# A change to a kernel

A Trainium2 kernel in raw Bass. Each change is traced through the code before it is run; then its result is given, and at the end why.

## The inputs

From the reference program:

~~~python
kernel_name = 'mk_cond_seq_d2_seqx_r8_16bda9'
~~~

The reference program's inputs, by name, type and shape:

~~~text
x: float32 [4, 256, 256]
cond_2048: float32 [4, 256]
pos_BxS: int32 [4, 256]
mask_1x1xSxS_ff0: float32 [1, 1, 256, 256]
mask_Bx1xSxS_bf1: bool [4, 1, 256, 256]
L0_cond_Wqkv: float32 [768, 256]
L0_cond_q_bias: float32 [256]
L0_cond_v_bias: float32 [256]
L0_cond_scale_mul_log: float32 [1, 16, 1, 1]
L0_cond_Wproj: float32 [256, 256]
L0_cond_bproj: float32 [256]
L0_cond_Wada: float32 [1536, 256]
L0_cond_bada: float32 [1536]
L0_cond_Wfc1: float32 [1024, 256]
L0_cond_bfc1: float32 [1024]
L0_cond_Wfc2: float32 [256, 1024]
L0_cond_bfc2: float32 [256]
L1_cond_norm_w: float32 [256, 256]
L1_cond_qkv_w: float32 [768, 256]
L1_cond_scale: float32 [4]
L1_cond_out_w: float32 [256, 256]
~~~

## The kernel

This version passes the check below. Parts that the changes do not touch are left out, as marked.

~~~python
from contextlib import ExitStack
import numpy as np
import concourse.bass as bass
from concourse import mybir
F32 = mybir.dt.float32
F32R = mybir.dt.float32r
BF16 = mybir.dt.bfloat16
I32 = mybir.dt.int32
ALU = mybir.AluOpType
ACT = mybir.ActivationFunctionType
AX = mybir.AxisListType
P = 128
B, L, C = 4, 256, 256
NT = B * L // P
TB = L // P
FC = C // P
H0, D0 = 16, C // 16
PAIRS = H0 // 2
SLOT = 64
H1, D1 = 4, C // 4
HID = 4 * C
HC = HID // P
# ... lines 23 to 27 left out
RING = 3
# ... lines 29 to 37 stand in the diff
    kind, b = stage.rstrip("0123456789"), stage[-1]
# ... lines 39 to 47 stand in the diff
        return [((w, t, u), "act") for t in tiles for w in ("qT", "kT") for u in range(2)]
    if kind in ("M", "MX", "X"):
# ... lines 50 to 63 left out
        return [(("aT", b), "dve"), (("pj", b), "dve")]
# ... lines 65 to 71 stand in the diff
        return [(("xT", 2, b), "act")] + [(("qk1", t), "act") for t in tiles] + [(("v1", b), "act")]
    if kind == "Rb":
        return [((w, t), "act") for t in tiles for w in ("q1T", "k1T0", "k1T1")]
    if kind in ("N", "NY", "Y"):
# ... lines 76 to 89 left out
        self.number, self.emptied = {}, {}
# ... lines 91 to 97 left out
        self.keys = list(self.number)
def positions(order, kinds):
    out = {}
    for stage in order:
        kind = stage.rstrip("0123456789")
        if kind in kinds:
            out[(kinds.index(kind), int(stage[-1]))] = len(out)
    return out
# ... lines 106 to 112 stand in the diff
        def sem(name):
            return ctx.enter_context(nc.semaphore(name))
        xs = sb("xs", [P, NT, C])
        x2 = sb("x2", [P, NT, C])
        wqkv_hi, wqkv_lo = (sb(n, [P, FC, 3 * C], F32R) for n in ("wqkv_hi", "wqkv_lo"))
        wp_hi, wp_lo = (sb(n, [P, FC, C], F32R) for n in ("wp_hi", "wp_lo"))
        wo_hi, wo_lo = (sb(n, [P, FC, C], F32R) for n in ("wo_hi", "wo_lo"))
# ... lines 120 to 126 stand in the diff
        ps = sb("ps", [P, 4, 2, TB, L])
# ... lines 128 to 132 left out
        o_raw = sb("o_raw", [P, 2, 2 * L])
        o_tok = sb("o_tok", [P, TB, C])
        at_hi, at_lo = (sb(n, [P, FC, L], F32R) for n in ("at_hi", "at_lo"))
        row = sb("row", [P, R_END])
        col = sb("col", [P, 24])
        rope_sb = sb("rope_sb", [P, TB, 2, D1 // 2])
        bias_sb = sb("bias_sb", [P, TB, L])
# ... lines 140 to 143 left out
        sel = sb("sel", [P, H1, P], F32R)
        silu = sb("silu", [P, 3, FC * B])
# ... lines 146 to 153 stand in the diff
        rstd = sb("rstd", [P, 3, B, TB])
# ... lines 155 to 160 stand in the diff
        sh1 = sb("sh1", [P, TB, 2 * H1])
# ... lines 162 to 164 left out
        cnt = sb("cnt", [P, 1])
        flag = sb("flag", [1, 1], I32)
        term = stage_a[:, 2048:2048 + C]
        wnorm_sb = gam[:, 0, :].rearrange("p (f n) -> p f n", f=FC)
        mask_u8 = o_tok[:, :, :].rearrange("p t n -> p (t n)").bitcast(mybir.dt.uint8)\
            .rearrange("p (b t k) -> p b t k", b=B, t=TB)
        sel_f = o_raw[:, 1, :].rearrange("p (h n) -> p h n", h=H1)
        srep = ps[:, 0].rearrange("p a b n -> p (a b n)").rearrange("p (c n) -> p c n", n=P)
# ... lines 173 to 180 stand in the diff
        w2_lo = kstk[:, 1, 8:16, :]
        gelu_u = ps[:, 0].rearrange("p a b n -> p (a b n)").rearrange("p (s n) -> p s n", s=2)
# ... lines 183 to 196 stand in the diff
        kzero_ready = sem("k_stack_zeros_ready")
        const_ready = sem("const_ready")
        ring_full = sem("ring_full")
        ring_dve, ring_act = sem("ring_emptied_by_vector"), sem("ring_emptied_by_scalar")
        silu_exp, silu_ready, srep_ready = sem("silu_exp"), sem("silu_ready"), sem("srep_ready")
        sml_min = sem("scale_mul_log_clamped")
        mod_ready = sem("mod_ready")
        scales_ready = sem("scales_ready")
        flag_ready = sem("flag_ready")
        w_hi, w_lo_d, w_lo_p = sem("weights_hi"), sem("weights_lo_vector"), sem("weights_lo_pool")
        xb_ready = sem("x_bias_ready")
# ... lines 208 to 221 stand in the diff
        sq_u, z_ready, t_ready, h_ready, h_hi_ready, h_lo_ready = (
            sem(n) for n in ("gelu_square", "gelu_poly", "gelu_tanh", "gelu_out", "h_hi_ready",
                             "h_lo_ready"))
        s_out = sem("out_stored")
        dve_step, pool_step = sem("vector_step"), sem("pool_step")
        block = ctx.enter_context(nc.Block())
        def full(key):
            return ring_full, ring_plan.number[key] + 1
        def emptied(key):
            engine, value = ring_plan.emptied[key]
            return (ring_dve if engine == "dve" else ring_act), value
        def bank(key):
            return ring[:, ring_plan.number[key] % RING, :]
# ... lines 235 to 237 left out
        def stepper(eng, s):
            count = [0]
            def step(ins):
                count[0] += 1
                ins.then_inc(s, 1)
                eng.wait_ge(s, count[0])
# ... lines 244 to 250 stand in the diff
            def load_x(b):
                sp.dma_start(xs[:, TB * b:TB * b + TB, :], x_v[:, TB * b:TB * b + TB, :])\
# ... lines 253 to 273 stand in the diff
            sp.wait_ge(w_lo_d, 2)
            sp.dma_start(stage_b[:, :].rearrange("p (f n) -> p f n", f=HC),
                         wfc2.rearrange("(f p) n -> p f n", p=P)).then_inc(s_w2, 16)
# ... lines 277 to 299 left out
        def _(pool):
# ... lines 301 to 305 left out
            step(g.memset(ident[:, :], 0.0))
            step(g.affine_select(out=ident[:, :], in_=ident[:, :], compare_op=ALU.not_equal, fill=1.0, base=0,
# ... lines 308 to 315 stand in the diff
            g.memset(shs1[:, :].bitcast(F32), 0.0)
            for j in range(2):
                step(g.affine_select(out=sel_f, in_=sel_f, compare_op=ALU.not_equal,
                                     fill=1.0, base=-H1 * j, pattern=[[-1, H1], [0, P]],
                                     channel_multiplier=1))
            g.tensor_copy(sel[:, :, :], sel_f).then_inc(const_ready, 1)
            def rstd_of(kind, b):
# ... lines 323 to 328 stand in the diff
                if kind == "G":
                    pool.wait_ge(s_mask, 16)
                    g.tensor_scalar(mask_add[:, :, :, :], mask_u8, -1.0, -NEG, ALU.add, ALU.mult)\
                     .then_inc(mask_ready, 1)
                if kind == "Pa":
                    rstd_of(0, b)
                    for t in range(TB * b, TB * b + TB):
                        pool.wait_ge(*emptied(("qk", t)))
                        if t >= TB:
                            pool.wait_ge(stk_hi, t - TB + 1)
# ... lines 339 to 353 stand in the diff
                    pool.wait_ge(xh_ready, norm_no[(0, b)] + 1)
# ... lines 355 to 369 left out
                if kind == "Wb":
# ... lines 371 to 377 left out
                    g.tensor_tensor(wo_lo[:, :, :], stage_b[:, 0:FC * C].rearrange("p (f n) -> p f n", f=FC),
                                    wo_hi[:, :, :], ALU.subtract).then_inc(w_lo_p, 1)
                if kind == "F":
# ... lines 381 to 390 stand in the diff
                    for t in range(TB * b, TB * b + TB):
                        pool.wait_ge(*emptied(("qk1", t)))
                        if t >= TB:
                            pool.wait_ge(stk1_hi, t - TB + 1)
# ... lines 395 to 408 stand in the diff
                            pool.wait_ge(w_hi, 5)
                            pool.wait_ge(w_lo_p, 3)
                        if t >= TB:
                            pool.wait_ge(rope_done, t - TB + 1)
# ... lines 413 to 421 left out
        def _(act):
            a = nc.scalar
            def split_hi(s, amount, dst, src):
                act.wait_ge(s, amount)
                a.activation(dst, src, ACT.Copy).then_inc(w_hi, 1)
            def modulate(kind, b):
                key = ("xT", kind, b)
                n = norm_no[(kind, b)]
# ... lines 430 to 435 stand in the diff
                for f in range(FC):
                    if kind == 2:
                        ins = a.activation(xmt[:, f, :], src[:, f, :], ACT.Identity, bias=0.0,
                                           scale=mod[:, 8 + f, b:b + 1])
                    else:
                        ins = a.activation(xmt[:, f, :], src[:, f, :], ACT.Identity,
                                           bias=mod[:, 4 + 2 * kind + f, b:b + 1],
                                           scale=mod[:, 2 * kind + f, b:b + 1])
                ins.then_inc(ring_act, 1)
# ... lines 445 to 469 left out
            for stage in ORDER:
# ... lines 471 to 499 left out
                if kind == "Pb":
                    for t in range(TB * b, TB * b + TB):
# ... lines 502 to 508 stand in the diff
                        a.activation(s[:, H0:2 * H0, 32:48], q[:, H0:2 * H0], ACT.Copy).then_inc(stk_hi, 1)
                    for t in range(TB * b, TB * b + TB):
                        tok = slice((t % TB) * P, (t % TB) * P + P)
# ... lines 512 to 544 left out
                if kind == "F":
# ... lines 546 to 559 left out
                    def gelu_mid(j):
                        n = (HC // 2) * b + j
                        act.wait_ge(z_ready, n + 1)
                        a.activation(gelu_z[:, n % 2, :], gelu_z[:, n % 2, :], ACT.Tanh, scale=GELU_C * GELU_A)\
# ... lines 564 to 577 stand in the diff
                        a.activation(s[:, H1:2 * H1, D1:2 * D1], r[:, H1:2 * H1], ACT.Copy).then_inc(stk1_hi, 1)
                    for t in range(TB * b, TB * b + TB):
                        tok = slice((t % TB) * P, (t % TB) * P + P)
# ... lines 581 to 611 left out
        def _(pe):
            mm = nc.tensor.matmul
            bias_flag = [None]
            def claim(key):
                before = previous_in_bank(key)
                if before is not None:
                    pe.wait_ge(*emptied(before))
                return bank(key)
            def three(dst, lhs, rhs, start, stop):
                mm(dst, lhs[0], rhs[0], start=start, stop=False)
                mm(dst, lhs[0], rhs[1], start=False, stop=False)
                return mm(dst, lhs[1], rhs[0], start=False, stop=stop)
# ... lines 624 to 629 stand in the diff
                dst = claim(key)
                pe.wait_ge(xh_ready, norm_no[(kind, b)] + 1)
                transposes(dst, [xh[:, t, f * P:(f + 1) * P] for f in range(FC) for t in range(TB)])\
                    .then_inc(ring_full, 1)
# ... lines 634 to 725 left out
            def project(b, names, w, source):
# ... lines 727 to 732 left out
                for i in range(TB):
                    tok = slice(i * P, i * P + P)
                    for f in range(FC):
                        last = three(dst[:, i * C:(i + 1) * C], (at_hi[:, f, tok], at_lo[:, f, tok]),
                                     (w[0][:, f, :], w[1][:, f, :]), f == 0, f == FC - 1)
                last.then_inc(ring_full, 1)
            for stage in ORDER:
                kind, b = stage.rstrip("0123456789"), stage[-1]
# ... lines 741 to 754 stand in the diff
                                      col[:, f * B:(f + 1) * B], start=(f == 0), stop=(f == FC - 1))
                    last.then_inc(ring_full, 1)
# ... lines 757 to 763 stand in the diff
                        for f in range(FC):
                            last = mm(dst, srep[:, f * B + i, :], wada_sb[:, f, 0:2 * C], start=(f == 0), stop=(f == FC - 1))
                        last.then_inc(ring_full, 1)
# ... lines 767 to 771 left out
                if kind == "Pb":
                    if b == 0:
                        pe.wait_ge(const_ready, 2)
# ... lines 775 to 781 stand in the diff
                                transposes(dst, [flat[:, base + (4 * u + i) * P:base + (4 * u + i + 1) * P]
                                                 for i in range(4)]).then_inc(ring_full, 1)
# ... lines 784 to 797 left out
                if kind == "F":
# ... lines 799 to 801 left out
                    for j in range(HC // 2):
                        dst = claim(("f1", b, j))
                        for i in range(2):
                            c = slice((2 * j + i) * P, (2 * j + i + 1) * P)
                            for f in range(FC):
# ... lines 807 to 812 stand in the diff
                    dst = claim(("f2", b))
                    pe.wait_ge(h_lo_ready, (HC // 2) * (b + 1))
# ... lines 815 to 821 stand in the diff
                    norm_transposed(2, b)
# ... lines 823 to 825 left out
                if kind == "Rb":
                    for t in range(TB * b, TB * b + TB):
                        pe.wait_ge(stk1_hi, t + 1)
# ... lines 829 to 835 stand in the diff
                    if y is not None:
# ... lines 837 to 875 left out
                    if y is not None:
# ... lines 877 to 897 left out
                        transposes(dst, [o_raw[:, 1, i * P:(i + 1) * P] for i in range(4)]).then_inc(ring_full, 1)
# ... lines 899 to 901 left out
# ... lines 902 to 907 stand in the diff
                for i in range(TB):
                    step(v.bn_aggr(mv[:, kind, b, i, :], bnst[:, kind, b, i, :]))
                if kind < 2:
                    v.tensor_scalar(ve[:, kind, b, :], mv[:, kind, b, :, 1], LN_EPS, None, ALU.add).then_inc(stats_ready, 1)
# ... lines 912 to 915 left out
            def normalise(kind, b, src):
                n = norm_no[(kind, b)]
                dve.wait_ge(rstd_ready, stat_no[(kind, b)] + 1)
                if n >= 1:
                    dve.wait_ge(*full(("xT",) + norm_at[n - 1]))
                for i in range(TB):
                    mean = mv[:, kind, b, i, 0:1] if kind < 2 else zero_col[:, :]
                    ins = v.tensor_scalar(xh[:, i, :], src[:, TB * b + i, :], mean, rstd[:, kind, b, i:i + 1],
                                          ALU.subtract, ALU.mult)
                ins.then_inc(xh_ready, 1)
            def split_norm(kind, b):
                n = norm_no[(kind, b)]
                dve.wait_ge(*emptied(("xT", kind, b)))
                if n >= 2:
                    dve.wait_ge(*full(last_matmul_of_norm(*norm_at[n - 2])))
                step(v.tensor_copy(xm_hi[:, n % 2], xmt[:, :, :]))
                v.tensor_tensor(xm_lo[:, n % 2], xmt[:, :, :], xm_hi[:, n % 2], ALU.subtract).then_inc(xm_ready, 1)
# ... lines 933 to 975 left out
            def split_attention(key, n):
                dve.wait_ge(at_hi_ready, n + 1)
                v.tensor_tensor(at_lo[:, :, :], bank(key).rearrange("p (f n) -> p f n", f=FC), at_hi[:, :, :],
                                ALU.subtract).then_inc(ring_dve, 1)
            for stage in ORDER:
                kind, b = stage.rstrip("0123456789"), stage[-1]
# ... lines 982 to 992 stand in the diff
                    v.tensor_tensor(silu[:, 2, :], silu[:, 0, :], col[:, 0:FC * B], ALU.mult).then_inc(silu_ready, 1)
                    dve.wait_ge(silu_ready, 1)
                    v.tensor_copy(srep, silu[:, 2, :].unsqueeze(2).to_broadcast([P, FC * B, P]))\
# ... lines 996 to 1013 stand in the diff
                        dve.wait_ge(w_hi, n + 1)
# ... lines 1015 to 1020 stand in the diff
                         .then_inc(ring_dve, 1)
                if kind == "Pa":
# ... lines 1023 to 1033 left out
                    if b == 0:
                        dve.wait_ge(const_ready, 3)
                    for i in range(TB):
                        ins = v.tensor_tensor(vs[:, b % 3, i, :, 0:D0],
# ... lines 1038 to 1061 stand in the diff
                         .then_inc(stk_lo, 1)
# ... lines 1063 to 1080 left out
                if kind == "F":
# ... lines 1082 to 1088 left out
                    def gelu_out(j):
                        n = (HC // 2) * b + j
                        dve.wait_ge(t_ready, n + 1)
# ... lines 1092 to 1103 stand in the diff
                if kind == "E":
                    dve.wait_ge(*full(("f2", b)))
# ... lines 1106 to 1108 left out
                    v.scalar_tensor_tensor(x2[:, batch, :], bank(("f2", b)).rearrange("p (t n) -> p t n", t=TB), 0.5,
                                           gam2, ALU.mult, ALU.mult).then_inc(ring_dve, 1)
                    dve.wait_ge(*emptied(("f2", b)))
                    v.tensor_tensor(xs[:, batch, :], x2[:, batch, :], xs[:, batch, :], ALU.add).then_inc(x3_ready, 1)
                    dve.wait_ge(x3_ready, b + 1)
                    statistics(2, b, xs)
# ... lines 1115 to 1128 stand in the diff
                        bb = rope_b[:, t % 2, :].rearrange("p (g d) -> p g d", d=D1 // 2)
                        if t == 0:
                            dve.wait_ge(s_rope, 16)
# ... lines 1132 to 1137 left out
                        b4 = rope_b[:, t % 2, :].rearrange("p (h s d) -> p h s d", s=2, d=D1 // 2)
# ... lines 1139 to 1152 stand in the diff
                            ins = v.tensor_tensor(sr[:, 2 * H1:3 * H1, i * D1:(i + 1) * D1], r[:, H1:2 * H1],
                                                  s[:, H1:2 * H1, 0:D1], ALU.subtract)
                        ins.then_inc(stk1_lo, 1)
# ... lines 1156 to 1213 left out
    rows = np.concatenate([arr(L0_cond_q_bias), np.zeros(C, np.float32), arr(L0_cond_v_bias), arr(L0_cond_bproj),
                           arr(L0_cond_bfc2), arr(L0_cond_bada)[:2 * C], arr(L0_cond_scale_mul_log).reshape(-1),
                           arr(L1_cond_scale)])[None, :]
# ... lines 1217 to 1219 left out
    rope = np.stack([np.cos(theta), np.sin(theta)], axis=1).astype(np.float32)
# ... lines 1221 to 1237 left out
~~~

## The check

Each version is built for the chip and then run in the instruction-level simulator with its race detector on. The run must end, and the outputs must be finite and agree with the reference within bounds. A version can fail by a data race, a semaphore race, a deadlock, NaN or inf, wrong values, a read of memory that it has not written, or a refusal by the build. The simulator fills memory that was never written with NaN and refuses most reads of bytes that still belong to an earlier tile.

## Change 1, to the kernel above

~~~diff
--- before.py
+++ after.py
@@ -29,9 +29,9 @@
 R_QK, R_V, R_PF, R_GAM, R_SML, R_SC = 0, 512, 768, 1280, 1792, 1808
 R_END = 1812
 ORDER = ["A", "Wq", "Pa0", "G", "Pb0", "Pa1", "M0", "Pb1", "Pa2", "MX10", "Pb2", "J0", "Pa3", "MX21",
-         "Pb3", "J1", "MX32", "Wa", "J2", "X3", "Wb", "T0", "J3", "F0", "T1", "E0", "F1", "T2",
-         "E1", "F2", "T3", "E2", "F3", "Ra0", "E3", "Rb0", "Ra1", "N0", "Rb1", "Ra2",
-         "NY10", "Rb2", "O0", "Ra3", "NY21", "Rb3", "O1", "NY32", "O2", "Y3", "O3"]
+         "Pb3", "J1", "MX32", "Wa", "J2", "X3", "Wb", "T0", "J3", "F0", "F1", "E0", "F2", "E1", "F3",
+         "E2", "Ra0", "E3", "Rb0", "Ra1", "N0", "Rb1", "Ra2", "NY10", "Rb2", "O0", "Ra3", "NY21",
+         "Rb3", "O1", "NY32", "O2", "Y3", "O3"]
 def mx_units(m):
     return [(("mx", m, i // PAIRS, i % PAIRS), "dve") for i in range(TB * PAIRS)]
 def units_of(stage):
@@ -39,9 +39,9 @@
     b = int(b) if b.isdigit() else None
     tiles = [TB * b + i for i in range(TB)] if b is not None else []
     if kind == "A":
-        return [(("ada",), "dve"), (("flag",), "dve")]
+        return [(("ada",), "dve")]
     if kind == "G":
-        return [(("gam", i), "dve") for i in range(B)]
+        return [(("ada2",), "dve"), (("flag",), "dve")] + [(("gam", i), "dve") for i in range(B)]
     if kind == "Pa":
         return [(("xT", 0, b), "act")] + [(("qk", t), "dve") for t in tiles] + [(("v", b), "dve")]
     if kind == "Pb":
@@ -65,7 +65,8 @@
     if kind == "T":
         return [(("xT", 1, b), "act")]
     if kind == "F":
-        return [(("f1", b, j), "act") for j in range(HC // 2)]
+        out = [(("f1", b, j), "act") for j in range(HC // 2)]
+        return out[:1] + [(("xT", 1, b + 1), "act")] + out[1:] if b < B - 1 else out
     if kind == "E":
         return [(("f2", b), "dve")]
     if kind == "Ra":
@@ -106,7 +107,8 @@
 def build(nc, x, wqkv, wproj, wada, wfc1, wfc2, wnorm, wqkv1, wout1, cols, rows, rope, bias, mask, out):
     ring_plan = Ring(ORDER)
     stat_no = positions(ORDER, ["Pa", "J", "E"])
-    norm_no = positions(ORDER, ["Pa", "T", "Ra"])
+    norm_keys = [key[1:] for key in ring_plan.keys if key[0] == "xT"]
+    norm_no = {key: n for n, key in enumerate(norm_keys)}
     with ExitStack() as ctx:
         def sb(name, shape, dt=F32):
             return ctx.enter_context(nc.sbuf_tensor(name, shape, dt))
@@ -120,7 +122,7 @@
         stage_a = sb("stage_a", [P, FC * 6 * C])
         stage_b = sb("stage_b", [P, 2048])
         gam = sb("gam", [P, B, 2 * C])
-        stack = sb("stack", [P, TB, 2 * H0, SLOT])
+        stack = sb("stack", [P, TB, 2 * H0, SLOT], F32R)
         qstk = sb("qstk", [P, 2, PAIRS, L], F32R)
         kstk = sb("kstk", [P, 2, H0, L], F32R)
         vs = sb("vs", [P, 3, TB, H0, 32])
@@ -146,8 +148,8 @@
         mod = sb("mod", [P, 10, B])
         sm = sb("sm", [P, H0])
         sqs = sb("sqs", [P, 2 * H1])
-        half_neg = sb("half_neg", [P, 2 * H0])
-        half_pos = sb("half_pos", [P, 2 * H1])
+        half_neg = sb("half_neg", [P, TB])
+        half_pos = sb("half_pos", [P, H1])
         bnst = sb("bnst", [P, 3, B, TB, 6])
         mv = sb("mv", [P, 3, B, TB, 2])
         ve = sb("ve", [P, 3, B, TB])
@@ -155,6 +157,7 @@
         zero_col = sb("zero_col", [P, 1])
         ss = sb("ss", [P, TB, 2 * H0])
         rn = sb("rn", [P, TB, 2 * H0])
+        nt = sb("nt", [P, TB, 2 * H0])
         nm = sb("nm", [P, TB, 2, PAIRS])
         shp = sb("shp", [P, TB, 2, 2 * PAIRS])
         shs = sb("shs", [2 * 2 * PAIRS, L])
@@ -173,8 +176,9 @@
         wada_sb = stage_a[:, :].rearrange("p (f n) -> p f n", f=FC)
         rope_a = stage_a[:, 0:1024].rearrange("p (t n) -> p t n", t=2)
         rope_b = stage_a[:, 1024:2048].rearrange("p (t n) -> p t n", t=2)
-        h_hi = qstk[:, 0]
-        h_lo = qstk[:, 1]
+        stack_flat = stack[:, :, :, :].rearrange("p t h s -> p t (h s)")
+        h_hi = (qstk[:, 0], stack_flat[:, 0].rearrange("p (c n) -> p c n", c=HC))
+        h_lo = (qstk[:, 1], stack_flat[:, 1].rearrange("p (c n) -> p c n", c=HC))
         w1_hi = kstk[:, 0, 0:8, :].rearrange("p a b -> p (a b)").rearrange("p (f n) -> p f n", f=FC)
         w1_lo = kstk[:, 0, 8:16, :].rearrange("p a b -> p (a b)").rearrange("p (f n) -> p f n", f=FC)
         w2_hi = kstk[:, 1, 0:8, :]
@@ -183,14 +187,14 @@
         gelu_z = ps[:, 1].rearrange("p a b n -> p (a b n)").rearrange("p (s n) -> p s n", s=2)
         k1 = kstk[:, 0, :, :].rearrange("p (s w h) n -> p s w h n", s=2, w=2)
         q1 = kstk[:, 1, 0:8, :].rearrange("p (s h) n -> p s h n", s=2)
-        stk1 = stack[:, :, :, :].rearrange("p t h s -> p t (h s)")[:, :, 0:12 * P]\
+        stk1 = stack_flat[:, :, 0:12 * P]\
             .rearrange("p t (g n) -> p t g n", g=12)
         v1 = vs[:, :, :, :, :].rearrange("p s t h d -> p s t (h d)")[:, :, :, 0:C]
         psx = ctx.enter_context(nc.psum_tensor("psx", [P, 2, 2, TB, L], F32))
         ring = ctx.enter_context(nc.psum_tensor("ring", [P, RING, 512], F32))
         pv = ctx.enter_context(nc.psum_tensor("pv", [P, 512], F32))
-        s_col, s_row, s_bias, s_mask, s_rope, s_norm, s_wada, s_wq, s_wp, s_w1, s_w2, s_wq1, s_wo = (
-            sem(f"in_{n}") for n in ("col", "row", "bias", "mask", "rope", "norm", "wada", "wq", "wp",
+        s_col, s_row, s_bias, s_mask, s_rope, s_norm, s_wada, s_wada2, s_wq, s_wp, s_w1, s_w2, s_wq1, s_wo = (
+            sem(f"in_{n}") for n in ("col", "row", "bias", "mask", "rope", "norm", "wada", "wada_rest", "wq", "wp",
                                      "w1", "w2", "wq1", "wo"))
         s_x = [sem(f"in_x{b}") for b in range(B)]
         mask_ready = sem("mask_ready")
@@ -208,14 +212,14 @@
         x2_ready, x2b_ready, x3_ready = sem("x2_ready"), sem("x2_bias_ready"), sem("x3_ready")
         stats_ready, rstd_ready = sem("stats_ready"), sem("rstd_ready")
         xh_ready, xmt_ready, xm_ready = sem("xh_ready"), sem("xmt_ready"), sem("xm_ready")
-        sq_ready, ss_ready, rn_ready = sem("sq_ready"), sem("ss_ready"), sem("rn_ready")
+        sq_ready, seed_ready, rn_ready = sem("sq_ready"), sem("seed_ready"), sem("rn_ready")
         qn_ready, stk_hi, stk_lo = sem("qn_ready"), sem("stack_hi"), sem("stack_lo")
         stk_hi_first, stk1_hi_first = sem("stack_hi_first"), sem("stack1_hi_first")
         nm_ready, shp_ready, shift_in = sem("negmax_ready"), sem("shift_ready"), sem("shift_in")
         s_full, exp_done = sem("scores_full"), sem("exp_done")
         pv_full, pv_taken = sem("pv_full"), sem("pv_taken")
         at_hi_ready, at_ready = sem("at_hi_ready"), sem("at_ready")
-        sq1_ready, ss1_ready, rn1_ready = sem("sq1_ready"), sem("ss1_ready"), sem("rn1_ready")
+        sq1_ready, seed1_ready, rn1_ready = sem("sq1_ready"), sem("seed1_ready"), sem("rn1_ready")
         cos_done, rope_done = sem("cos_done"), sem("rope_done")
         stk1_hi, stk1_lo = sem("stack1_hi"), sem("stack1_lo")
         sh1_ready = sem("shift1_ready")
@@ -244,7 +248,7 @@
             return step
         def last_matmul_of_norm(kind, b):
             return [("v", b), ("f1", b, HC // 2 - 1), ("v1", b)][kind]
-        norm_at = {n: key for key, n in norm_no.items()}
+        norm_at = norm_keys
         @block.sync
         def _(sp):
             x_v = x.rearrange("(t p) c -> p t c", p=P)
@@ -253,21 +257,28 @@
                   .then_inc(s_x[b], 16)
             sp.dma_start(col[:, :], cols).then_inc(s_col, 16)
             load_x(0)
-            sp.dma_start(wada_sb, wada.rearrange("(f p) n -> p f n", p=P)).then_inc(s_wada, 16)
+            wada_v = wada.rearrange("(f p) n -> p f n", p=P)
+            def load_wada(a, b_, arrived):
+                sp.dma_start(wada_sb[:, :, a:b_], wada_v[:, :, a:b_]).then_inc(arrived, 16)
+            load_wada(2 * C, 3 * C, s_wada)
+            load_wada(4 * C, 5 * C, s_wada)
             sp.dma_start(stage_b[:, 0:FC * 3 * C].rearrange("p (f n) -> p f n", f=FC),
                          wqkv.rearrange("(f p) n -> p f n", p=P)).then_inc(s_wq, 16)
-            sp.dma_start(row[:, :], rows.to_broadcast([P, R_END]))\
-              .then_inc(s_row, 16)
+            sp.dma_start(row[:, :], rows.to_broadcast([P, R_END])).then_inc(s_row, 16)
+            load_wada(3 * C, 4 * C, s_wada2)
+            load_wada(5 * C, 6 * C, s_wada2)
+            load_wada(0, 2 * C, s_wada2)
+            sp.dma_start(wnorm_sb, wnorm.rearrange("(f p) n -> p f n", p=P)).then_inc(s_norm, 16)
+            load_x(1)
             sp.dma_start(stage_b[:, FC * 3 * C:FC * 4 * C].rearrange("p (f n) -> p f n", f=FC),
                          wproj.rearrange("(f p) n -> p f n", p=P)).then_inc(s_wp, 16)
-            for b in range(1, B):
-                load_x(b)
-            sp.dma_start(wnorm_sb, wnorm.rearrange("(f p) n -> p f n", p=P)).then_inc(s_norm, 16)
+            load_x(2)
+            load_x(3)
             sp.dma_start(bias_sb[:, :, :], bias.rearrange("(t p) k -> p t k", p=P)).then_inc(s_bias, 16)
             sp.dma_start(rope_sb[:, :, :, :], rope.rearrange("(t p) s d -> p t s d", p=P)).then_inc(s_rope, 16)
             sp.dma_start(mask_u8, mask.rearrange("b (t p) k -> p b t k", p=P)).then_inc(s_mask, 16)
             sp.wait_ge(*emptied(("gam", B - 1)))
-            sp.wait_ge(*emptied(("ada",)))
+            sp.wait_ge(*emptied(("ada2",)))
             sp.dma_start(stage_a[:, 0:FC * HID].rearrange("p (f n) -> p f n", f=FC),
                          wfc1.rearrange("(f p) n -> p f n", p=P)).then_inc(s_w1, 16)
             sp.wait_ge(w_hi, 2)
@@ -308,8 +319,8 @@
                                  pattern=[[-1, P]], channel_multiplier=1))
             g.tensor_copy(ident_b[:, :], ident[:, :])
             g.memset(ones[:, :], 1.0).then_inc(const_ready, 1)
-            step(g.memset(stack[:, :, :, 48:64], 0.0))
-            g.memset(stack[:, :, H0:2 * H0, 48:50], 1.0).then_inc(const_ready, 1)
+            step(g.memset(stack[:, :, :, 48:64].bitcast(F32), 0.0))
+            g.memset(stack[:, :, H0:2 * H0, 48:50].bitcast(F32), 1.0).then_inc(const_ready, 1)
             step(g.memset(vs[:, :, :, :, 16:32], 0.0))
             g.memset(vs[:, :, :, :, 16:17], 1.0).then_inc(const_ready, 1)
             step(g.memset(sel_f, 0.0))
@@ -323,6 +334,14 @@
                 pool.wait_ge(stats_ready, stat_no[(kind, b)] + 1)
                 g.tensor_tensor(rstd[:, kind, b, :], ve[:, kind, b, :], half_neg[:, 0:TB], ALU.pow)\
                  .then_inc(rstd_ready, 1)
+            def inverse_root(seeded, b, n):
+                pool.wait_ge(seeded, b + 1)
+                y, x_, t = rn[:, :, 0:n], ss[:, :, 0:n], nt[:, :, 0:n]
+                for _ in range(3):
+                    step(g.tensor_tensor(t, x_, y, ALU.mult))
+                    step(g.tensor_tensor(t, t, y, ALU.mult))
+                    step(g.tensor_scalar(t, t, -0.5, 1.5, ALU.mult, ALU.add))
+                    step(g.tensor_tensor(y, y, t, ALU.mult))
             for stage in ORDER:
                 kind, b = stage.rstrip("0123456789"), stage[-1]
                 b = int(b) if b.isdigit() else None
@@ -339,15 +358,11 @@
                             pool.wait_ge(stk_lo, t - TB + 1)
                         g.tensor_tensor(qn[:, t % TB, :], qk[:, t % TB, :], qk[:, t % TB, :], ALU.mult)\
                          .then_inc(sq_ready, 1)
-                    for t in range(TB * b, TB * b + TB):
-                        pool.wait_ge(ss_ready, t + 1)
-                        if t >= TB:
-                            pool.wait_ge(qn_ready, t - TB + 1)
-                        step(g.tensor_tensor(rn[:, t % TB, :], ss[:, t % TB, :], half_neg[:, :], ALU.pow))
-                        if t == 0:
-                            pool.wait_ge(scales_ready, 1)
-                        g.tensor_tensor(rn[:, t % TB, 0:H0], rn[:, t % TB, 0:H0], sm[:, :], ALU.mult)\
-                         .then_inc(rn_ready, 1)
+                    inverse_root(seed_ready, b, 2 * H0)
+                    if b == 0:
+                        pool.wait_ge(scales_ready, 1)
+                    g.tensor_tensor(rn[:, :, 0:H0], rn[:, :, 0:H0], sm[:, :].unsqueeze(1).to_broadcast([P, TB, H0]),
+                                    ALU.mult).then_inc(rn_ready, 1)
                 if kind == "J":
                     tiles = slice(TB * b, TB * b + TB)
                     pool.wait_ge(*emptied(("gam", b)))
@@ -381,10 +396,8 @@
                     for j in range(HC // 2):
                         n = (HC // 2) * b + j
                         pool.wait_ge(h_hi_ready, n + 1)
-                        if b >= 1:
-                            pool.wait_ge(*full(("f2", b - 1)))
-                        g.tensor_tensor(h_lo[:, 2 * j:2 * j + 2, :], gelu_u[:, n % 2, :].rearrange("p (a n) -> p a n", a=2),
-                                        h_hi[:, 2 * j:2 * j + 2, :], ALU.subtract).then_inc(h_lo_ready, 1)
+                        g.tensor_tensor(h_lo[b % 2][:, 2 * j:2 * j + 2, :], gelu_u[:, n % 2, :].rearrange("p (a n) -> p a n", a=2),
+                                        h_hi[b % 2][:, 2 * j:2 * j + 2, :], ALU.subtract).then_inc(h_lo_ready, 1)
                 if kind == "E":
                     rstd_of(2, b)
                 if kind == "Ra":
@@ -395,14 +408,9 @@
                             pool.wait_ge(stk1_lo, t - TB + 1)
                         g.tensor_tensor(qn[:, t % TB, :], qk[:, t % TB, :], qk[:, t % TB, :], ALU.mult)\
                          .then_inc(sq1_ready, 1)
-                    for t in range(TB * b, TB * b + TB):
-                        pool.wait_ge(ss1_ready, t + 1)
-                        if t >= TB:
-                            pool.wait_ge(rope_done, t - TB + 1)
-                        step(g.tensor_tensor(rn[:, t % TB, 0:2 * H1], ss[:, t % TB, 0:2 * H1],
-                                             half_neg[:, 0:2 * H1], ALU.pow))
-                        g.tensor_tensor(rn[:, t % TB, 0:2 * H1], rn[:, t % TB, 0:2 * H1], sqs[:, :], ALU.mult)\
-                         .then_inc(rn1_ready, 1)
+                    inverse_root(seed1_ready, b, 2 * H1)
+                    g.tensor_tensor(rn[:, :, 0:2 * H1], rn[:, :, 0:2 * H1],
+                                    sqs[:, :].unsqueeze(1).to_broadcast([P, TB, 2 * H1]), ALU.mult).then_inc(rn1_ready, 1)
                     for t in range(TB * b, TB * b + TB):
                         if t == 0:
                             pool.wait_ge(s_rope, 16)
@@ -430,6 +438,8 @@
                 act.wait_ge(*full(key))
                 if n == 0:
                     act.wait_ge(mod_ready, 1)
+                if kind == 1 and b == 0:
+                    act.wait_ge(mod_ready, 2)
                 if n >= 1:
                     act.wait_ge(xm_ready, n)
                 src = bank(key).rearrange("p (f n) -> p f n", f=FC)
@@ -502,7 +512,7 @@
                         act.wait_ge(qn_ready, t + 1)
                         if t >= TB:
                             act.wait_ge(*full(("kT", t - TB, 1)))
-                        s = stack[:, t % TB].bitcast(F32R)
+                        s = stack[:, t % TB]
                         q = qn[:, t % TB, :].rearrange("p (h d) -> p h d", d=D0)
                         a.activation(s[:, :, 0:16], q, ACT.Copy).then_inc(stk_hi_first, 1)
                         a.activation(s[:, 0:H0, 16:32], q[:, 0:H0], ACT.Copy)
@@ -564,14 +574,16 @@
                          .then_inc(t_ready, 1)
                     for j in range(HC // 2):
                         gelu_in(j)
+                        if j == 0 and b < B - 1:
+                            modulate(1, b + 1)
                         if j >= 1:
                             gelu_mid(j - 1)
                     gelu_mid(HC // 2 - 1)
                 if kind == "Rb":
                     for t in range(TB * b, TB * b + TB):
                         act.wait_ge(rope_done, t + 1)
-                        act.wait_ge(*full(("k1T1", t - TB) if t >= TB else ("kT", NT - 1, 1)))
-                        s = stk1[:, t % TB].bitcast(F32R)
+                        act.wait_ge(*full(("k1T1", t - TB) if t >= TB else ("f2", B - 1)))
+                        s = stk1[:, t % TB]
                         r = qn[:, t % TB, :].rearrange("p (h d) -> p h d", d=D1)
                         a.activation(s[:, 0:H1, 0:D1], r[:, 0:H1], ACT.Copy)
                         a.activation(s[:, H1:2 * H1, 0:D1], r[:, H1:2 * H1], ACT.Copy).then_inc(stk1_hi_first, 1)
@@ -624,6 +636,12 @@
             def transposes(dst, sources, idt=None):
                 for i, src in enumerate(sources):
                     last = nc.tensor.transpose(dst[:, i * P:(i + 1) * P], src, ident[:, :])
+                return last
+            def adaptive(dst, chunks):
+                for j in chunks:
+                    for f in range(FC):
+                        last = mm(dst[:, B * j:B * j + B], wada_sb[:, f, 2 * C + j * P:2 * C + (j + 1) * P],
+                                  silu[:, 2, f * B:(f + 1) * B], start=(f == 0), stop=(f == FC - 1))
                 return last
             def norm_transposed(kind, b):
                 key = ("xT", kind, b)
@@ -741,14 +759,14 @@
                 b = int(b) if b.isdigit() else None
                 if kind == "A":
                     pe.wait_ge(const_ready, 1)
-                    pe.wait_ge(s_wada, 16)
+                    pe.wait_ge(s_wada, 32)
+                    pe.wait_ge(silu_ready, 1)
+                    adaptive(claim(("ada",)), (0, 1, 4, 5)).then_inc(ring_full, 1)
+                if kind == "G":
+                    pe.wait_ge(s_wada2, 48)
                     pe.wait_ge(s_norm, 16)
-                    pe.wait_ge(silu_ready, 1)
-                    dst = claim(("ada",))
-                    for j in range(8):
-                        for f in range(FC):
-                            mm(dst[:, B * j:B * j + B], wada_sb[:, f, 2 * C + j * P:2 * C + (j + 1) * P],
-                               silu[:, 2, f * B:(f + 1) * B], start=(f == 0), stop=(f == FC - 1))
+                    dst = claim(("ada2",))
+                    adaptive(dst, (2, 3, 6, 7))
                     for j in range(FC):
                         for f in range(FC):
                             last = mm(dst[:, B * (8 + j):B * (9 + j)], wnorm_sb[:, f, j * P:(j + 1) * P],
@@ -757,7 +775,6 @@
                     dst = claim(("flag",))
                     pe.wait_ge(flag_ready, 1)
                     mm(dst[0:1, 0:1], cnt[:, :], ones[:, 0:1], start=True, stop=True).then_inc(ring_full, 1)
-                if kind == "G":
                     pe.wait_ge(srep_ready, 1)
                     for i in range(B):
                         dst = claim(("gam", i))
@@ -775,7 +792,7 @@
                     for t in range(TB * b, TB * b + TB):
                         pe.wait_ge(stk_hi, t + 1)
                         pe.wait_ge(stk_lo, t + 1)
-                        flat = stack[:, t % TB].rearrange("p h s -> p (h s)")
+                        flat = stack_flat[:, t % TB].bitcast(F32)
                         for w, base in (("qT", 0), ("kT", H0 * SLOT)):
                             for u in range(2):
                                 dst = claim((w, t, u))
@@ -807,6 +824,8 @@
                                 last = three(dst[:, i * L:(i + 1) * L], (w1_hi[:, f, c], w1_lo[:, f, c]),
                                              operand(1, b, f, slice(0, L)), f == 0, f == FC - 1)
                         last.then_inc(ring_full, 1)
+                        if j == 0 and b < B - 1:
+                            norm_transposed(1, b + 1)
                 if kind == "E":
                     if b == 0:
                         pe.wait_ge(w_lo_p, 2)
@@ -815,7 +834,7 @@
                     for i in range(TB):
                         tok = slice(i * P, i * P + P)
                         for c in range(HC):
-                            last = three(dst[:, i * C:(i + 1) * C], (h_hi[:, c, tok], h_lo[:, c, tok]),
+                            last = three(dst[:, i * C:(i + 1) * C], (h_hi[b % 2][:, c, tok], h_lo[b % 2][:, c, tok]),
                                          (w2_hi[:, c, :], w2_lo[:, c, :]), c == 0, c == HC - 1)
                     last.then_inc(ring_full, 1)
                 if kind == "Ra":
@@ -829,7 +848,7 @@
                         pe.wait_ge(stk1_lo, t + 1)
                         for i, w in enumerate(("q1T", "k1T0", "k1T1")):
                             dst = claim((w, t))
-                            transposes(dst, [stk1[:, t % TB, 4 * i + h, :] for h in range(H1)]).then_inc(ring_full, 1)
+                            transposes(dst, [stk1[:, t % TB, 4 * i + h, :].bitcast(F32) for h in range(H1)]).then_inc(ring_full, 1)
                 if kind in ("N", "NY", "Y"):
                     m = int(stage[-2]) if kind == "NY" else (b if kind == "N" else None)
                     y = b if kind in ("NY", "Y") else None
@@ -902,6 +921,26 @@
         def _(dve):
             v = nc.vector
             step = stepper(dve, dve_step)
+            def adaptive(key, firsts, with_norm):
+                dve.wait_ge(*full(key))
+                src = bank(key)[:, 0:10 * B].rearrange("p (j n) -> p j n", n=B)
+                for j in firsts:
+                    last = v.tensor_tensor(mod[:, j:j + 2, :], src[:, j:j + 2, :],
+                                           col[:, 8 + j:10 + j].unsqueeze(2).to_broadcast([P, 2, B]), ALU.add)
+                    if j < 4:
+                        step(last)
+                if with_norm:
+                    last = v.tensor_scalar(mod[:, 8:10, :], src[:, 8:10, :], 1.0, None, ALU.add)
+                last.then_inc(ring_dve, 1)
+                dve.wait_ge(*emptied(key))
+                v.tensor_scalar(mod[:, firsts[0]:firsts[0] + 2, :], mod[:, firsts[0]:firsts[0] + 2, :], 1.0, None,
+                                ALU.add).then_inc(mod_ready, 1)
+            def seed(b, n, least, seeded):
+                y, x_, t = rn[:, :, 0:n], ss[:, :, 0:n], nt[:, :, 0:n]
+                step(least)
+                step(v.tensor_scalar(t.bitcast(I32), x_.bitcast(I32), 1, None, ALU.logical_shift_right))
+                v.tensor_scalar(y.bitcast(I32), t.bitcast(I32), -1.0, float(0x5f3759df), ALU.mult, ALU.add)\
+                 .then_inc(seeded, 1)
             def statistics(kind, b, src):
                 for i in range(TB):
                     step(v.bn_stats(bnst[:, kind, b, i, :], src[:, TB * b + i, :]))
@@ -982,11 +1021,6 @@
                 b = int(b) if b.isdigit() else None
                 tiles = [TB * b + i for i in range(TB)] if b is not None else []
                 if kind == "A":
-                    for s in range(2):
-                        pair = kstk[:, s, :, :].rearrange("p (a c) n -> p a c n", c=2)
-                        v.memset(pair[0:SLOT, :, 1, :].bitcast(F32), 0.0)
-                        ins = v.memset(pair[SLOT:P, :, 0, :].bitcast(F32), 0.0)
-                    ins.then_inc(kzero_ready, 1)
                     dve.wait_ge(silu_exp, 1)
                     step(v.tensor_scalar(silu[:, 1, :], silu[:, 0, :], 1.0, None, ALU.add))
                     step(v.reciprocal(silu[:, 0, :], silu[:, 1, :]))
@@ -996,18 +1030,7 @@
                      .then_inc(srep_ready, 1)
                     dve.wait_ge(s_row, 16)
                     v.tensor_scalar(sm[:, :], row[:, R_SML:R_SML + H0], LOG100, None, ALU.min).then_inc(sml_min, 1)
-                    dve.wait_ge(*full(("ada",)))
-                    src = bank(("ada",))[:, 0:10 * B].rearrange("p (j n) -> p j n", n=B)
-                    step(v.tensor_tensor(mod[:, 0:8, :], src[:, 0:8, :], col[:, 8:16].unsqueeze(2).to_broadcast([P, 8, B]),
-                                         ALU.add))
-                    v.tensor_scalar(mod[:, 8:10, :], src[:, 8:10, :], 1.0, None, ALU.add).then_inc(ring_dve, 1)
-                    v.tensor_scalar(mod[:, 0:4, :], mod[:, 0:4, :], 1.0, None, ALU.add).then_inc(mod_ready, 1)
-                    dve.wait_ge(s_bias, 16)
-                    step(v.tensor_scalar(bias_sb[:, :, :], bias_sb[:, :, :], -3.0e38, None, ALU.max))
-                    v.tensor_scalar(o_raw[:, 0, :], bias_sb[:, :, :].rearrange("p t n -> p (t n)"), 0.0, None,
-                                    ALU.not_equal, ALU.add, accum_out=cnt[:, :]).then_inc(flag_ready, 1)
-                    dve.wait_ge(*full(("flag",)))
-                    v.tensor_copy(flag[:, :], bank(("flag",))[0:1, 0:1]).then_inc(ring_dve, 1)
+                    adaptive(("ada",), (0, 4), False)
                 if kind == "Wq":
                     for n, (hi, lo, src) in enumerate(((wqkv_hi, wqkv_lo, stage_b[:, 0:FC * 3 * C]),
                                                        (wp_hi, wp_lo, stage_b[:, FC * 3 * C:FC * 4 * C]))):
@@ -1015,6 +1038,18 @@
                         v.tensor_tensor(lo[:, :, :], src.rearrange("p (f n) -> p f n", f=FC), hi[:, :, :], ALU.subtract)\
                          .then_inc(w_lo_d, 1)
                 if kind == "G":
+                    for s in range(2):
+                        pair = kstk[:, s, :, :].rearrange("p (a c) n -> p a c n", c=2)
+                        v.memset(pair[0:SLOT, :, 1, :].bitcast(F32), 0.0)
+                        ins = v.memset(pair[SLOT:P, :, 0, :].bitcast(F32), 0.0)
+                    ins.then_inc(kzero_ready, 1)
+                    dve.wait_ge(s_bias, 16)
+                    step(v.tensor_scalar(bias_sb[:, :, :], bias_sb[:, :, :], -3.0e38, None, ALU.max))
+                    v.tensor_scalar(o_raw[:, 0, :], bias_sb[:, :, :].rearrange("p t n -> p (t n)"), 0.0, None,
+                                    ALU.not_equal, ALU.add, accum_out=cnt[:, :]).then_inc(flag_ready, 1)
+                    adaptive(("ada2",), (2, 6), True)
+                    dve.wait_ge(*full(("flag",)))
+                    v.tensor_copy(flag[:, :], bank(("flag",))[0:1, 0:1]).then_inc(ring_dve, 1)
                     for i in range(B):
                         dve.wait_ge(*full(("gam", i)))
                         v.tensor_tensor(gam[:, i, :], bank(("gam", i)), row[:, R_GAM:R_GAM + 2 * C], ALU.add)\
@@ -1038,24 +1073,26 @@
                                               bank(("v", b))[:, i * C:(i + 1) * C].rearrange("p (a d) -> p a d", d=D0),
                                               row[:, R_V:R_V + C].rearrange("p (a d) -> p a d", d=D0), ALU.add)
                     ins.then_inc(ring_dve, 1)
+                    if b >= 1:
+                        dve.wait_ge(rn_ready, b)
                     for t in tiles:
                         dve.wait_ge(sq_ready, t + 1)
-                        if t >= TB:
-                            dve.wait_ge(rn_ready, t - TB + 1)
                         step(v.tensor_reduce(ss[:, t % TB, :], qn[:, t % TB, :].rearrange("p (h d) -> p h d", d=D0),
                                              AX.X, ALU.add))
-                        v.tensor_scalar(ss[:, t % TB, :], ss[:, t % TB, :], 1e-24, None, ALU.max).then_inc(ss_ready, 1)
+                    if b >= 1:
+                        dve.wait_ge(qn_ready, TB * b)
+                    seed(b, 2 * H0, v.tensor_scalar(ss[:, :, :], ss[:, :, :], 1e-24, None, ALU.max), seed_ready)
                 if kind == "Pb":
+                    dve.wait_ge(rn_ready, b + 1)
                     for t in tiles:
-                        dve.wait_ge(rn_ready, t + 1)
                         v.tensor_tensor(qn[:, t % TB, :].rearrange("p (h d) -> p h d", d=D0),
                                         qk[:, t % TB, :].rearrange("p (h d) -> p h d", d=D0),
                                         rn[:, t % TB, :].unsqueeze(2).to_broadcast([P, 2 * H0, D0]), ALU.mult)\
                          .then_inc(qn_ready, 1)
                     for t in tiles:
                         dve.wait_ge(stk_hi_first, t + 1)
-                        s = stack[:, t % TB]
-                        sr = s.bitcast(F32R)
+                        sr = stack[:, t % TB]
+                        s = sr.bitcast(F32)
                         q = qn[:, t % TB, :].rearrange("p (h d) -> p h d", d=D0)
                         v.tensor_tensor(sr[:, 0:H0, 32:48], q[:, 0:H0], s[:, 0:H0, 0:16], ALU.subtract)
                         v.tensor_tensor(sr[:, H0:2 * H0, 16:32], q[:, H0:2 * H0], s[:, H0:2 * H0, 0:16], ALU.subtract)\
@@ -1092,12 +1129,18 @@
                         v.scalar_tensor_tensor(gelu_u[:, n % 2, :], gelu_z[:, n % 2, :], 1.0, gelu_u[:, n % 2, :],
                                                ALU.add, ALU.mult).then_inc(h_ready, 1)
                         dve.wait_ge(h_ready, n + 1)
-                        if b >= 1:
-                            dve.wait_ge(*full(("f2", b - 1)))
-                        v.tensor_copy(h_hi[:, 2 * j:2 * j + 2, :], gelu_u[:, n % 2, :].rearrange("p (a n) -> p a n", a=2))\
+                        if b >= 2:
+                            dve.wait_ge(*full(("f2", b - 2)))
+                        if b == 1:
+                            dve.wait_ge(*full(("kT", NT - 1, 1)))
+                        v.tensor_copy(h_hi[b % 2][:, 2 * j:2 * j + 2, :], gelu_u[:, n % 2, :].rearrange("p (a n) -> p a n", a=2))\
                          .then_inc(h_hi_ready, 1)
+                    if b < B - 1:
+                        normalise(1, b + 1, x2)
                     for j in range(HC // 2):
                         gelu_poly(j)
+                        if j == 0 and b < B - 1:
+                            split_norm(1, b + 1)
                         if j >= 1:
                             gelu_out(j - 1)
                     gelu_out(HC // 2 - 1)
@@ -1115,14 +1158,16 @@
                 if kind == "Ra":
                     normalise(2, b, xs)
                     split_norm(2, b)
+                    if b >= 1:
+                        dve.wait_ge(rn1_ready, b)
                     for t in tiles:
                         dve.wait_ge(sq1_ready, t + 1)
-                        if t >= TB:
-                            dve.wait_ge(rn1_ready, t - TB + 1)
                         step(v.tensor_reduce(ss[:, t % TB, 0:2 * H1], qn[:, t % TB, :].rearrange("p (h d) -> p h d", d=D1),
                                              AX.X, ALU.add))
-                        v.tensor_scalar(ss[:, t % TB, 0:2 * H1], ss[:, t % TB, 0:2 * H1], 1e-6, None, ALU.add)\
-                         .then_inc(ss1_ready, 1)
+                    if b >= 1:
+                        dve.wait_ge(rope_done, TB * b)
+                    seed(b, 2 * H1, v.tensor_scalar(ss[:, :, 0:2 * H1], ss[:, :, 0:2 * H1], 1e-6, None, ALU.add),
+                         seed1_ready)
                 if kind == "Rb":
                     for t in tiles:
                         x_ = qk[:, t % TB, :].rearrange("p (g d) -> p g d", d=D1 // 2)
@@ -1139,14 +1184,14 @@
                         r4 = qn[:, t % TB, :].rearrange("p (h s d) -> p h s d", s=2, d=D1 // 2)
                         v.tensor_tensor(r4[:, :, 0, :], a4[:, :, 0, :], b4[:, :, 1, :], ALU.subtract)
                         step(v.tensor_tensor(r4[:, :, 1, :], a4[:, :, 1, :], b4[:, :, 0, :], ALU.add))
-                        dve.wait_ge(rn1_ready, t + 1)
+                        dve.wait_ge(rn1_ready, b + 1)
                         r = qn[:, t % TB, :].rearrange("p (h d) -> p h d", d=D1)
                         v.tensor_tensor(r, r, rn[:, t % TB, 0:2 * H1].unsqueeze(2).to_broadcast([P, 2 * H1, D1]), ALU.mult)\
                          .then_inc(rope_done, 1)
                     for t in tiles:
                         dve.wait_ge(stk1_hi_first, t + 1)
-                        s = stk1[:, t % TB]
-                        sr = s.bitcast(F32R)
+                        sr = stk1[:, t % TB]
+                        s = sr.bitcast(F32)
                         r = qn[:, t % TB, :].rearrange("p (h d) -> p h d", d=D1)
                         v.tensor_tensor(sr[:, 0:H1, D1:2 * D1], r[:, 0:H1], s[:, 0:H1, 0:D1], ALU.subtract)
                         for i in range(2):
~~~

### Trace

1. Hunks, in order.
- ORDER drops T1–T3 and runs F0, F1, E0, F2, E1, F3, E2, Ra0, E3.
- units_of: A keeps ("ada",); G gains ("ada2",) and ("flag",); F puts xT(1,b+1) after its first f1 unit.
- norm_no and norm_at come from the ring keys.
- stack becomes F32R; half_neg and half_pos shrink; nt is added.
- h_hi and h_lo become pairs: qstk for even b, stack for odd b.
- s_wada2, seed_ready and seed1_ready are new; ss_ready and ss1_ready go.
- wada is loaded in five pieces and the loads are reordered.
- Pool: three Newton steps replace pow in Pa and Ra; several waits go.
- ACT: mod_ready 2, modulate inside F, Rb waits on f2 of B-1.
- PE: adaptive, norm_transposed inside F, bitcasts on transposes.
- DVE: adaptive and seed; memsets and bias count move to G; normalise and split_norm move inside F.

2. wada pieces. Chunk j starts at column 2C + 128j. Chunks 0,1 lie in 2C..3C and 4,5 in 4C..5C, which are the two s_wada loads; `pe.wait_ge(s_wada, 32)` needs both in full. Chunks 2,3 and 6,7 lie in 3C..4C and 5C..6C, and gam uses 0..2C: three loads, `pe.wait_ge(s_wada2, 48)`. Could a shared semaphore pass early? The Trainium skill's DMA page warns that partial completions of two transfers mix, but 32 and 48 are the totals, so no partial mix reaches them.

3. mod values. Call one writes mod 0,1,4,5, waits its own ring_dve value, adds 1 to 0:2 and raises mod_ready to 1. Kind 0 reads scale 0,1 and bias 4,5. Call two writes 2,3,6,7 and 8,9, then adds 1 to 2:4; kind 1 reads 2,3 and 6,7 after `act.wait_ge(mod_ready, 2)`. The first tensor_tensor of each call is stepped, so the in-place add sees it. wnorm_sb is gam[:, 0]; DVE overwrites it only after full(("gam", 0)), which PE raises after the ada2 matmuls. The w1 load into stage_a waits on gam 3 and ada2, both later than ada.

4. Ring at the start: ada 0, xT 1, qk0 2, qk1 3, v 4, ada2 5, flag 6, gam 7–10. PE claims ada2 (bank 2) after qk0 is emptied by DVE in Pa0, which DVE runs before G. DVE empties ada2, flag, gam in that order, matching the plan. Is there a cycle through flag? DVE raises flag_ready before it waits for ada2, and s_bias has no upstream wait. No cycle. srep sits in ps[:, 0] and its gam matmuls precede M0 on PE. Moving the kstk memsets to G still leaves them ahead of Pb0 on DVE; the waiter on kzero_ready is left out.

5. Seed arithmetic. `logical_shift_right` by 1 is a raw-bit operation; the next instruction computes -t + 0x5f3759df in fp32. By the skill's Vector page integers above 2^24 round, here by at most about 64 to 128 in a bit pattern near 2^30, a relative error near 1e-5 in the seed. The seed's own 3.4% becomes 0.17%, then 4e-6, then fp32 rounding after `for _ in range(3)`. With ss at 1e-24, y is 1e12 and x*y 1e-12, so nothing overflows. The result is ss to the power -1/2, as pow gave.

6. Hazards of ss, rn, nt. Pa0: seed_ready reaches 1; Pool steps, multiplies by sm after scales_ready, rn_ready 1. Pb0 waits rn_ready 1. Pa1: DVE waits rn_ready 1 before rewriting ss, qn_ready 2 before seed writes rn and nt. Pa3: rn_ready 3, qn_ready 6. Last Pb3: rn_ready 4. Ra0 has no such wait, but Pb3 on DVE already waited for Pool's last use, and the step waits that follow on DVE cover Pb3's own reads of rn, the last ones. The argument `least` is emitted when seed is called, before the body, and step then waits for it: the order is correct.

7. Removed Pool waits. rope_done also shielded the rope scratch that Pool appears to fill afterwards. For Ra1, Pool now waits seed1_ready 2, which DVE raises only after `dve.wait_ge(rope_done, TB * b)` = 2. The protection carries over; likewise qn_ready for rn. The qn squares keep their stk_hi/stk_lo waits.

8. stack as h. A slot is 2*16*64 = 2048 elements, exactly HC*256. Odd b writes h_hi to slot 0 and h_lo to slot 1. At b=1 DVE waits full(("kT", 7, 1)), PE's last transpose of stack. Does Pool, which lost its f2 wait, need it? It waits h_hi_ready n+1, raised after DVE's wait, so it is ordered. At b=2 DVE waits f2 0, at b=3 f2 1. In Rb0 ACT waits f2 3, raised by E3, which precedes Rb0 on PE; DVE's low halves follow stk1_hi_first. The ones at 48:50 are lost, but nothing printed needs them after Pb3.

9. F0 in order. DVE: normalise(1,1), poly0, split_norm(1,1), poly1, out0. PE: f1 0, transposes, f1 1. ACT: in0, modulate, in1, mid0. normalise waits for xT(1,0) full, from T0. PE's transposes wait xh_ready 6. modulate n=5 waits xm_ready 5, from T0. split_norm waits on modulate, which waits on nothing later in DVE. out0 needs mid0, which follows in1, fed by f1 1 on PE. No cycle. The ring_act order f1 0, xT, f1 1 equals the plan.

10. xm slots. norm_no runs (0,0..3)=0..3, (1,0..3)=4..7, (2,0..3)=8..11. split n=5 waits for v 3; n=6 in F1 waits f1(0,3); n=7 in F2 waits f1(1,3). Each is on PE before the new wait. F3 has no xT, in units_of and in all three engine loops.

11. F1 before E0. F1 needs no f2. F2's out waits f2 0, issued on PE at E0, ahead of F2; E0 needs h_lo_ready 4, already met by F0. E0 overwrites x2 of batch 0, while pending normalisations read batches 2 and 3. Pool and DVE both run F1, E0, F2, so rstd order equals stat_no.

12. Legality. Transposes read `.bitcast(F32)`, h matmuls read F32R written as F32R by DVE and Pool; Pool touches SBUF only. The tensors' own sizes grow by 256 - 120 - 16 = 120 bytes; the total cannot be formed from the lines printed. Uses of half_pos at its new width are left out.

13. Weighing. No printed line leaves a hazard open. The riskiest access is the odd-b h pair over stack; full(("kT", NT - 1, 1)) and full(("f2", B - 1)) bound it on both sides. Remaining doubt lies in the left-out lines and the space total. The expected result is a pass.

Verdict before the run: it passes the check (chance of passing: 77 in 100).

### Result

The version passed the check.

## Why change 1 passed

A near version failed with a semaphore race:

~~~text
SemaphoreRace: PE (I-1181) waits for semaphore $106 in_wada >= 32, which can be met by SP (I-54) (incremented it to 16), SP (I-55) (incremented it to 32) and also by SP (I-59) (incremented it to 64), SP (I-60) (incremented it to 80): on hardware the wait may pass after either.
~~~

From that version to this one:

~~~diff
--- before.py
+++ after.py
@@ -194,6 +194,6 @@
         ring = ctx.enter_context(nc.psum_tensor("ring", [P, RING, 512], F32))
         pv = ctx.enter_context(nc.psum_tensor("pv", [P, 512], F32))
-        s_col, s_row, s_bias, s_mask, s_rope, s_norm, s_wada, s_wq, s_wp, s_w1, s_w2, s_wq1, s_wo = (
-            sem(f"in_{n}") for n in ("col", "row", "bias", "mask", "rope", "norm", "wada", "wq", "wp",
+        s_col, s_row, s_bias, s_mask, s_rope, s_norm, s_wada, s_wada2, s_wq, s_wp, s_w1, s_w2, s_wq1, s_wo = (
+            sem(f"in_{n}") for n in ("col", "row", "bias", "mask", "rope", "norm", "wada", "wada_rest", "wq", "wp",
                                      "w1", "w2", "wq1", "wo"))
         s_x = [sem(f"in_x{b}") for b in range(B)]
@@ -259,14 +259,14 @@
             load_x(0)
             wada_v = wada.rearrange("(f p) n -> p f n", p=P)
-            def load_wada(a, b_):
-                sp.dma_start(wada_sb[:, :, a:b_], wada_v[:, :, a:b_]).then_inc(s_wada, 16)
-            load_wada(2 * C, 3 * C)
-            load_wada(4 * C, 5 * C)
+            def load_wada(a, b_, arrived):
+                sp.dma_start(wada_sb[:, :, a:b_], wada_v[:, :, a:b_]).then_inc(arrived, 16)
+            load_wada(2 * C, 3 * C, s_wada)
+            load_wada(4 * C, 5 * C, s_wada)
             sp.dma_start(stage_b[:, 0:FC * 3 * C].rearrange("p (f n) -> p f n", f=FC),
                          wqkv.rearrange("(f p) n -> p f n", p=P)).then_inc(s_wq, 16)
             sp.dma_start(row[:, :], rows.to_broadcast([P, R_END])).then_inc(s_row, 16)
-            load_wada(3 * C, 4 * C)
-            load_wada(5 * C, 6 * C)
-            load_wada(0, 2 * C)
+            load_wada(3 * C, 4 * C, s_wada2)
+            load_wada(5 * C, 6 * C, s_wada2)
+            load_wada(0, 2 * C, s_wada2)
             sp.dma_start(wnorm_sb, wnorm.rearrange("(f p) n -> p f n", p=P)).then_inc(s_norm, 16)
             load_x(1)
@@ -764,5 +764,5 @@
                     adaptive(claim(("ada",)), (0, 1, 4, 5)).then_inc(ring_full, 1)
                 if kind == "G":
-                    pe.wait_ge(s_wada, 80)
+                    pe.wait_ge(s_wada2, 48)
                     pe.wait_ge(s_norm, 16)
                     dst = claim(("ada2",))
~~~

The weak point is the split wada load. `adaptive(claim(("ada",)), (0, 1, 4, 5))` may start once columns 2C..3C and 4C..5C have landed, while three further pieces of the same tensor are still in flight.

The passing version gives the early pieces `s_wada` and the rest `s_wada2`. `pe.wait_ge(s_wada, 32)` equals everything two loads can add, and `pe.wait_ge(s_wada2, 48)` everything three can add, so neither wait passes until all its loads are complete.

The near version sent all five to `s_wada`. Its PE I-1181 wait for `in_wada >= 32` could be met by SP I-54 and I-55, and also by I-59 and I-60, as the message says. Nothing makes SP hold the later loads behind that wait. Their counts of 64 and 80 make I-59 and I-60 the fourth and fifth of the five loads, so two of the three late ones. The late wait at 80 was that version's full total; the message does not blame it.

The message decides the case: a wait must not be satisfiable by an increment that it did not count and that is ordered neither after the wait nor after the increments that it counted. The Trainium skill's DMA page gives the chip's reason: DMAs finish without FIFO order and their engines' increments mix, so 32 can arrive before both wanted pieces. This kernel was not run on a chip to show that harm.

The trace in hindsight. The forecast was right. Step 2 decided it: each wait equals the total of its own semaphore, which the near version's message confirms as the point that matters.

Step 11 is false in "pending normalisations read batches 2 and 3". Batch 2 is normalised in F1, ahead of E0 on DVE, so only batch 3 is still pending; its conclusion stands.

The pass settles, for this check, the doubts about the left-out lines and the space total in steps 4 and 12, and shows step 5's arithmetic to be accurate enough for the bounds, though not its error figures. It settles nothing about the chip.

To carry over. When one load is split into pieces that are waited for at different times, check that each wait's value is the full total of its semaphore, or that every later increment is ordered after the wait or after the loads that it counts; an intermediate total can be filled by later loads that nothing holds back.
